# A change to a kernel

A Trainium2 kernel in raw Bass. Each change is traced through the code before it is run; then its result is given, and at the end why.

## The inputs

From the reference program:

~~~python
kernel_name = 'mk_xattn_seq_d1_seqx_r8_48d724'
~~~

The reference program's inputs, by name, type and shape:

~~~text
x: float32 [8, 256, 128]
ctx_768: float32 [8, 1601, 96]
L0_xattn_wq1: float32 [128, 1024]
L0_xattn_wk1: float32 [128, 1024]
L0_xattn_wv1: float32 [128, 1024]
L0_xattn_wo1: float32 [1024, 128]
L0_xattn_bo1: float32 [128]
L0_xattn_g1: float32 [128]
L0_xattn_b1: float32 [128]
L0_xattn_wq2: float32 [128, 1024]
L0_xattn_wk2: float32 [96, 1024]
L0_xattn_wv2: float32 [96, 1024]
L0_xattn_wo2: float32 [1024, 128]
L0_xattn_bo2: float32 [128]
L0_xattn_g2: float32 [128]
L0_xattn_b2: float32 [128]
L0_xattn_w_ff1: float32 [128, 1024]
L0_xattn_b_ff1: float32 [1024]
L0_xattn_w_ff2: float32 [512, 128]
L0_xattn_b_ff2: float32 [128]
L0_xattn_g3: float32 [128]
L0_xattn_b3: float32 [128]
~~~

## The kernel

This version passes the check below. Parts that the changes do not touch are left out, as marked.

~~~python
from contextlib import ExitStack
import concourse.bass as bass
from concourse import mybir
F32 = mybir.dt.float32
F32R = mybir.dt.float32r
ACT = mybir.ActivationFunctionType
ALU = mybir.AluOpType
AX = mybir.AxisListType
P = 128
AUG = 96
EPS = 1e-5
PAIR = 2
NSB = 3
NPS = 4
LEAD_PE = 3
LEAD_ACT = 2
LEAD_DVE = 1
class Shapes:
    def __init__(self, x, ctx, wq, wff1):
        self.B, self.SQ, self.D = x.shape
        _, self.SK, self.DC = ctx.shape
# ... lines 22 to 44 left out
        self.ahead = ahead
        self.nq = nq
        self.mx_groups = mx_groups
# ... lines 48 to 56 left out
class Pair:
    def __init__(self, b, bs, hp, np_):
        self.b, self.bs, self.hp, self.np_ = b, bs, hp, np_
        self.g = b * np_ + hp
    def next(self, n, last_b):
        if self.hp + n < self.np_:
            return Pair(self.b, self.bs, self.hp + n, self.np_)
        if last_b:
            return None
        return Pair(self.b + 1, self.bs + 1, self.hp + n - self.np_, self.np_)
def build(nc, x, ctx, w, out):
    sh = Shapes(x, ctx, w["wq1"], w["w_ff1"])
    B, SQ, D, H, NP_, QT, W, CT, DC = sh.B, sh.SQ, sh.D, sh.H, sh.NP, sh.QT, sh.W, sh.CT, sh.DC
    NSLAB, HC, FC, HD = sh.NSLAB, sh.HC, sh.FC, sh.HD
# ... lines 71 to 75 left out
    SELF = Stage("self", QT, [P] * QT, P, P, 4, 4, 2, 0, [0, 1, 2, 0, 1, 2, 0, 1])
    CROSS = Stage("cross", CT, [P] * (CT - 1) + [sh.CLAST], DC + 1, DC, 2, 4, 16, 4,
                  [t % NSB for t in range(CT)] + [(t + 1) % NSB for t in range(CT)])
    STAGES = (SELF, CROSS)
    with ExitStack() as stack:
# ... lines 81 to 85 left out
        xs = sb("xs", [P, NSLAB, D])
        z = sb("z", [P, 2, 4, D])
# ... lines 88 to 98 left out
        bo = sb("bo", [P, 3, D])
        bff1 = sb("bff1", [P, 2 * FC])
        raw = sb("raw", [P, 3, HD])
        wo = sb("wo", [P, HC, D])
        wt = sb("wt", [P, 3, HC, P])
        a_hi = sb("a_hi", [P, H, P], F32R)
        a_lo = sb("a_lo", [P, H, P], F32R)
        bm = sb("bm", [P, H, D + 2])
# ... lines 107 to 110 left out
        craw = sb("craw", [P, CT, DC])
        ct_hi = sb("ct_hi", [DC + 1, 2, SKP], F32R)
        ct_lo = sb("ct_lo", [DC + 1, 2, SKP], F32R)
        cn_hi = sb("cn_hi", [P, 2, CT, DC + 2], F32R)
        cn_lo = sb("cn_lo", [P, 2, CT, DC + 2], F32R)
# ... lines 116 to 124 left out
        o_sum = sb("o_sum", [P, QT, D])
        o_sb = sb("o_sb", [P, PAIR, QT, D])
        w1_hi = sb("w1_hi", [P, 2 * sh.FF], F32R)
        w1_lo = sb("w1_lo", [P, 2 * sh.FF], F32R)
        w2 = sb("w2", [P, FC, D])
        banks = [stack.enter_context(nc.psum_tensor(f"bank{i}", [P, 512], F32)) for i in range(8)]
        s_ps = banks[0:3]
        u_ps = banks[3]
        mx_ps = banks[4:6]
# ... lines 134 to 140 stand in the diff
            sem(n) for n in ("x_in", "x0_in", "bias_in", "consts", "ctx_in", "stored"))
        w_in = [sem(f"w{c}_in") for c in "qkv"]
        wo_in, ff_in, mt_made, mt_step, bias_added = (
            sem(n) for n in ("wo_in", "ff_in", "mt_made", "mt_step", "bias_added"))
        w_ready, w_hi, w_act, w_dve, bm_set, ones_set = (
            sem(n) for n in ("w_ready", "w_hi", "w_act", "w_dve", "bm_set", "ones_set"))
        wff_ready, wff_hi, wff_lo = sem("wff_ready"), sem("wff_hi"), sem("wff_lo")
        LN = ("var_ready", "rstd_made", "stat_step", "row_step", "z_made", "zt_ready")
        S = {}
        for st in STAGES:
            S[st.name] = {n: sem(f"{st.name}_{n}") for n in (
                "scores_ready", "exp_done", "plo_done", "pv_done", "q_ready", "qhi_done", "qlo_done",
                "mx_ready", "mx_read", "negm_ready", "u_copied", "out_ready", "rden_made",
                "out_read", "half_added", "pair_added", "batch_added", "zhi_done", "zlo_done", "chi_done", "vhi_done",
                "vlo_done") + LN}
        for st in STAGES:
            S[st.name]["mrow_in"] = [sem(f"{st.name}_mrow_in{k}") for k in range(st.nq)]
        FFN = {n: sem(f"ff_{n}") for n in LN}
# ... lines 159 to 161 left out
        def pairs(eng, st, body):
            def batch(b, bs, last):
                for hp in range(NP_):
                    body(Pair(b, bs, hp, NP_), last)
            batch(0, 0, False)
            with eng.Fori(0, (B - 2) // 2) as i:
                for k in range(2):
                    batch(i * 2 + (1 + k), 1 + k, False)
            batch(B - 1, B - 1, True)
        def ahead_pairs(st):
            return [Pair(0, 0, n, NP_) for n in range(st.ahead)]
        def tile_ahead(st, pr, t, n, last):
            nxt = pr.next((t + n) // st.nt, last)
            return (nxt, (t + n) % st.nt) if nxt else None
        def first_tiles(st, n):
            return [(Pair(0, 0, i // st.nt, NP_), i % st.nt) for i in range(n)]
        def needs_prep(st, pr, last):
# ... lines 179 to 184 stand in the diff
            steps = [[] for _ in range(st.nt)]
            nxt = pr.next(st.ahead, last)
            prep = needs_prep(st, pr, last)
            if st is SELF:
                before = pr.next(st.ahead - 1, last)
                if before:
                    steps[0].append(("mx", (before, range(1, 2))))
                if nxt:
                    steps[0].append(("q", None))
                steps[0].append(("scale", 2))
                if nxt:
                    steps[1].append(("mx", (nxt, range(0, 1))))
                if prep:
                    steps[1].append(("z", None))
                steps[1].append(("out", None))
                return steps, nxt
            first = isinstance(pr.g, int) and pr.g == 0
            n0, n1 = (7, CT) if first else (1, 9) if prep else (1, CT)
            if first:
                for k in range(6):
                    steps[k].append(("mx", (pr.next(1, last), share(k, 6))))
            if nxt:
                steps[n0 - 1].append(("q", None))
                for k in range(n0, n1):
                    steps[k].append(("mx", (nxt, share(k - n0, n1 - n0))))
            steps[2].append(("out", None))
            steps[3].append(("scale", 1))
            if prep:
                steps[4].append(("z", None))
                for k in range(4):
                    steps[9 + k].append(("prep", range(k, k + 1)))
            return steps, nxt
        CGROUPS = [range(0, 4), range(4, 8), range(8, 12), range(12, CT)]
# ... lines 218 to 224 stand in the diff
            return sum(by_act(i) for i in range(fill + 1))
        def dve_count(fill):
            return fill + 1 - act_count(fill)
        def width(n):
            return (len(CGROUPS[n]) - 1) * P + (sh.CLAST if n == len(CGROUPS) - 1 else P)
        def heads(t, half, odd, c):
            return t[:, 8 * half + odd:8 * half + odd + 7:2, 0:c]
        def fill_bank(fill):
            return s_ps[fill % NSB]
        def fill_view(fill, c, rows=P):
            return fill_bank(fill)[0:rows, 0:4 * c].rearrange("p (h c) -> p h c", h=4)
        t_ps = [s_ps[2], u_ps, o_ps, m_ps]
        gate_ps = [s_ps[0], mx_ps[0]]
        lin_ps = [s_ps[1], mx_ps[1]]
        ff2_ps = [s_ps[2], u_ps]
        def ffx(c):
            t = wt[:, 0:2].rearrange("p a c d -> p (a c d)") if c % 2 == 0 else raw[:, 1:3].rearrange("p a c -> p (a c)")
# ... lines 242 to 249 left out
        def mrows(sp, st):
            s = S[st.name]
            def row(pr):
                if st is SELF:
                    sp.wait_ge(s["mx_read"], mx_count(st, pr) + st.mx_groups)
# ... lines 255 to 260 left out
            def body(pr, last):
                if st is CROSS and pr.hp == 0 and not last:
# ... lines 263 to 265 left out
                nxt = pr.next(st.ahead, last)
                if nxt:
                    row(nxt)
            for pr in ahead_pairs(st):
# ... lines 270 to 272 left out
        def _(sp):
            for i, n in enumerate(("wq1", "wk1", "wv1")):
                sp.dma_start(raw[:, i, :], w[n]).then_inc(w_in[i], 16)
            sp.dma_start(wo[:], w["wo1"].rearrange("(c p) d -> p c d", p=P)).then_inc(wo_in, 16)
            sp.dma_start(xs[:, QT:], x[1:B].rearrange("b (t p) d -> p (b t) d", p=P)).then_inc(x_in, 16)
            load_context(sp, 0)
            sp.wait_ge(w_ready, 6)
            for i, n in enumerate(("wq2", "wk2", "wv2")):
                sp.dma_start(raw[0:w[n].shape[0], i, :], w[n]).then_inc(w_in[i], 16)
            sp.wait_ge(w_ready, NWG)
            sp.dma_start(wo[:], w["wo2"].rearrange("(c p) d -> p c d", p=P)).then_inc(wo_in, 16)
            mrows(sp, SELF)
            sp.wait_ge(w_ready, NWG + 6)
# ... lines 286 to 306 left out
        def _(pool):
# ... lines 308 to 312 left out
            def add_pairs(st):
# ... lines 314 to 316 left out
                def body(pr, last):
                    if st is CROSS and needs_prep(st, pr, last):
                        if not (isinstance(pr.b, int) and pr.b == 0):
                            pool.wait_ge(s["pv_done"], pr.b * (NP_ * CT))
# ... lines 321 to 323 left out
                    if last and st is SELF and pr.hp == 5:
                        power(S["cross"], 0, 0, QT)
                    if last and st is CROSS and pr.hp == NP_ - 1:
                        for c in range(3):
                            power(FFN, c, c % 2, 4)
                    pool.wait_ge(s["out_read"], pr.g + 1)
                    if pr.hp == 0:
                        if not (isinstance(pr.b, int) and pr.b == 0):
                            pool.wait_ge(s["batch_added"], pr.b)
                        n = STAGES.index(st)
                        before = bo[:, n:n + 1, :].to_broadcast([P, QT, D])
# ... lines 335 to 350 left out
            g.memset(bm[:], 0.0).then_inc(bm_set, 1)
            pool.wait_ge(bm_set, 1)
            g.memset(bm[AUG:AUG + 1, :, D:D + 1], 1.0).then_inc(bm_set, 1)
            g.memset(ct_hi[AUG:AUG + 1].bitcast(F32), 1.0).then_inc(ones_set, 1)
            pool.wait_ge(ones_set, 1)
            g.memset(cn_hi[:, :, :, DC:DC + 2].bitcast(F32), 1.0).then_inc(ones_set, 1)
            g.memset(cn_lo[:, :, :, DC:DC + 2].bitcast(F32), 0.0).then_inc(ones_set, 1)
            pool.wait_ge(consts, 5)
            power(S["self"], 0, 0, QT)
            pool.wait_ge(bias_in, 64)
            add_pairs(SELF)
            pool.wait_ge(S["self"]["pair_added"], B * NP_)
            g.memset(bm[AUG:AUG + 1, :, 0:D], 0.0).then_inc(bm_set, 1)
            pool.wait_ge(bm_set, 3)
            add_pairs(CROSS)
            for c in range(4):
                if c == 0:
                    power(FFN, 3, 1, 4)
                pool.wait_ge(FFN["z_made"], c + 1)
                v = xs[:, 4 * c:4 * c + 4, :]
                g.tensor_tensor(out=v, in0=v, in1=bo[:, 2:3, :].to_broadcast([P, 4, D]),
                                op=ALU.add).then_inc(bias_added, 1)
        @block.scalar
        def _(act):
            def copy(dst, src):
                return nc.scalar.activation(dst, src, ACT.Copy)
            def context_groups(groups, b, kp):
                s = S["cross"]
                for n in groups:
                    fill = b * (16 * NP_ + 4) + n
# ... lines 381 to 389 stand in the diff
                    if i < 6 and by_act(fill):
                        m, k = i // 2, i % 2
                        c = P if m == 0 else rows
                        copy(wt[:, m, 4 * k:4 * k + 4, 0:c], fill_view(fill, c)).then_inc(w_act, 1)
# ... lines 394 to 403 stand in the diff
                        step()
            def scale_out(s, g):
                act.wait_ge(s["rden_made"], g + 1)
                act.wait_ge(s["pair_added"], count(g))
                for hh, bank in enumerate((o_ps, m_ps)):
                    for j in range(QT):
                        i = nc.scalar.activation(o_sb[:, hh, j, :], bank[:, j * (D + 2):j * (D + 2) + D], ACT.Copy,
                                                 scale=rden[:, QT * hh + j:QT * hh + j + 1])
                i.then_inc(s["out_read"], 1)
            def z_parts(st, b, kp):
                s = S[st.name]
                act.wait_ge(s["zt_ready"], b + 1)
                i = copy(zt_hi[:, kp, :], q_bank[st][:, 0:SQ])
                if st is SELF:
                    i = copy(zn_hi[:, kp, :, :], z[:, kp, 0:QT, :])
                i.then_inc(s["zhi_done"], 1)
            def attention(st):
                s = S[st.name]
                def queries(pr):
                    act.wait_ge(s["q_ready"], pr.g + 1)
                    copy(q_hi[0:st.qrows, pr.hp % st.nq, :], q_bank[st][0:st.qrows, :]).then_inc(s["qhi_done"], 1)
                def u_copy(g, k):
                    act.wait_ge(s["pv_done"], (g + 1) * st.nt)
                    act.wait_ge(s["out_ready"], count(g - 1))
                    copy(u_sb[0:st.drows, k, :], u_ps[0:st.drows, :]).then_inc(s["u_copied"], 1)
                def exponentials(pr, t):
# ... lines 430 to 432 left out
                    nc.scalar.activation(p_32[0:kr, k, :], s_ps[bank][0:kr, :], ACT.Exp, scale=SCALE)
                    nc.scalar.activation(p_hi[0:kr, k, :], s_ps[bank][0:kr, :], ACT.Exp,
                                         scale=SCALE).then_inc(s["exp_done"], 1)
                def body(pr, last):
                    steps, nxt = plan(st, pr, last)
                    for t in range(st.nt):
                        if t == 0 and not (isinstance(pr.g, int) and pr.g == 0):
                            u_copy(pr.g - 1, (pr.hp - 1) % 2)
                        ahead = tile_ahead(st, pr, t, LEAD_ACT, last)
                        if ahead:
                            exponentials(*ahead)
                        for what, arg in steps[t]:
                            if what == "z":
                                z_parts(st, pr.b + 1, (pr.bs + 1) % 2)
                            if what == "prep":
                                context_groups(arg, pr.b + 1, (pr.bs + 1) % 2)
                            if what == "q":
# ... lines 450 to 457 stand in the diff
                if st is SELF:
                    scale_out(s, B * NP_ - 2)
                u_copy(B * NP_ - 1, (NP_ - 1) % 2)
            for i in (1, 2, 3):
                act.dma_start(gcol[:, i - 1:i], w[f"g{i}"].rearrange("(p o) -> p o", o=1)).then_inc(gb_in[i - 1], 16)
# ... lines 463 to 465 left out
            for i, n in enumerate(("bo1", "bo2", "b_ff2")):
                act.dma_start(bo[:, i, :], w[n].rearrange("(o d) -> o d", o=1).to_broadcast([P, D])).then_inc(bias_in, 16)
# ... lines 468 to 470 left out
            weights(0, {Z_AFTER: z_first(SELF)})
            attention(SELF)
            weights(1, {LAST_AFTER: [lambda: scale_out(S["self"], B * NP_ - 1)], Z_AFTER: z_first(CROSS)})
            attention(CROSS)
            for k in range(2):
                act.wait_ge(wff_ready, k + 1)
                copy(w1_hi[:, k * 512:(k + 1) * 512], s_ps[k][:]).then_inc(wff_hi, 1)
            def high(c):
                act.wait_ge(FFN["zt_ready"], c + 1)
                copy(q_hi[:, c, :], t_ps[c][:]).then_inc(ffz_hi, 1)
            high(0)
            scale_out(S["cross"], B * NP_ - 1)
# ... lines 483 to 493 left out
        def _(dve):
            v = nc.vector
            def context_groups(groups, b, kp):
                s = S["cross"]
                for n in groups:
                    dve.wait_ge(s["chi_done"], b * 4 + n + 1)
                    cols = slice(CGROUPS[n][0] * P, CGROUPS[n][0] * P + width(n))
                    i = v.tensor_tensor(out=ct_lo[0:DC, kp, cols], in0=mx_ps[n % 2][0:DC, 0:width(n)],
                                        in1=ct_hi[0:DC, kp, cols].bitcast(F32), op=ALU.subtract)
# ... lines 503 to 511 stand in the diff
                            m, k = i // 2, i % 2
# ... lines 513 to 528 stand in the diff
                        step()
            def make_mt(parts):
                dve.wait_ge(consts, 3)
                for k, i in parts:
                    dve.wait_ge(gb_in[i], 32)
                    v.tensor_scalar(mt[:, k, :], fold[:], gcol[:, i:i + 1], None, ALU.mult).then_inc(mt_step, 1)
                for k, i in parts:
                    dve.wait_ge(mt_step, k + 1)
                    col = mt[:, k, AUG:AUG + 1]
                    if k == 1:
                        ins = v.memset(col, 0.0)
                    else:
                        ins = v.tensor_copy(col, bcol[:, i:i + 1])
                    ins.then_inc(mt_made, 1)
            def row_tiles(b):
                return [xs[:, bass.ds(b * QT + i, 1), :].rearrange("p o d -> p (o d)") for i in range(QT)]
            def ln_stats(s, tiles, c, k):
                n = len(tiles)
                for i in range(n):
                    v.bn_stats(stats[:, k, i, :], tiles[i]).then_inc(s["stat_step"], 1)
                dve.wait_ge(s["stat_step"], c * (2 * n) + n)
                v.tensor_copy(veps[:, k, 0:1], stats[:, k, 0, 0:1])
                for i in range(n):
                    v.bn_aggr(mv[:, k, i, :], stats[:, k, i, :]).then_inc(s["stat_step"], 1)
                dve.wait_ge(s["stat_step"], c * (2 * n) + 2 * n)
                v.tensor_scalar(veps[:, k, 0:n], mv[:, k, 0:n, 1], EPS, None, ALU.add).then_inc(s["var_ready"], 1)
# ... lines 555 to 562 left out
            def z_parts(st, b, kp):
                s = S[st.name]
# ... lines 565 to 567 left out
                if st is SELF:
# ... lines 569 to 571 left out
            def denominators(st, g):
                s = S[st.name]
                dve.wait_ge(s["out_ready"], g + 1)
                for hh, bank in enumerate((o_ps, m_ps)):
                    den = bank[:, 0:QT * (D + 2)].rearrange("p (j c) -> p j c", j=QT)[:, :, D:D + 1]
                    i = v.reciprocal(rden[:, QT * hh:QT * hh + QT].rearrange("p (j o) -> p j o", o=1), den)
                i.then_inc(s["rden_made"], 1)
            def add_batch(st, b):
                s = S[st.name]
                dve.wait_ge(s["pair_added"], (b + 1) * NP_)
                rows = xs[:, bass.ds(b * QT, QT), :]
                v.tensor_tensor(out=rows, in0=o_sum[:], in1=rows, op=ALU.add).then_inc(s["batch_added"], 1)
            def next_norm(st, hp, t):
                if st is SELF and (hp, t) == (6, 1):
                    ln_stats(S["cross"], row_tiles(0), 0, 0)
                if st is CROSS and hp == NP_ - 1:
                    if t == 4:
                        ln_stats(FFN, chunk_tiles(0), 0, 0)
                    if t == 5:
                        ln_stats(FFN, chunk_tiles(1), 1, 1)
                    if t == 6:
                        ln_rows(FFN, chunk_tiles(0), 0, 0)
                    if t == 7:
                        ln_rows(FFN, chunk_tiles(1), 1, 1)
                    if t == 8:
                        ln_stats(FFN, chunk_tiles(2), 2, 0)
            def attention(st):
                s = S[st.name]
                def queries(pr):
                    k = pr.hp % st.nq
                    dve.wait_ge(s["qhi_done"], pr.g + 1)
                    v.tensor_tensor(out=q_lo[0:st.qrows, k, :], in0=q_bank[st][0:st.qrows, :],
                                    in1=q_hi[0:st.qrows, k, :].bitcast(F32), op=ALU.subtract).then_inc(s["qlo_done"], 1)
                def maxima(pr, groups, mx=mx_banks[st]):
                    k = pr.hp % st.nq
                    for n in groups:
                        dve.wait_ge(s["mx_ready"], mx_count(st, pr) + n + 1)
                        if n == 0:
                            dve.wait_ge(s["mrow_in"][k], count(pr.g // st.nq * 64))
                        if st is SELF:
                            src = mx[n % len(mx)][:].rearrange("p (j k) -> p j k", j=QT)
                            v.tensor_reduce(negm[:, k, QT * n:QT * n + QT], src, AX.X, ALU.max,
                                            negate=True).then_inc(s["mx_read"], 1)
                        else:
                            v.tensor_reduce(mxp[:, k, n // 4, n % 4:n % 4 + 1], mx[n % len(mx)][:, 0:MXW[n % 4]],
                                            AX.X, ALU.max).then_inc(s["mx_read"], 1)
                    if st is CROSS and n == st.mx_groups - 1:
                        dve.wait_ge(s["mx_read"], mx_count(st, pr) + n + 1)
                        v.tensor_reduce(negm[:, k, :], mxp[:, k], AX.X, ALU.max, negate=True).then_inc(s["negm_ready"], 1)
# ... lines 621 to 625 left out
                def body(pr, last):
                    steps, nxt = plan(st, pr, last)
                    for t in range(st.nt):
                        ahead = tile_ahead(st, pr, t, LEAD_DVE, last)
                        if ahead:
                            low_part(*ahead)
                        for what, arg in steps[t]:
                            if what == "z":
                                z_parts(st, pr.b + 1, (pr.bs + 1) % 2)
                            if what == "prep":
                                context_groups(arg, pr.b + 1, (pr.bs + 1) % 2)
                            if what == "q":
                                queries(nxt)
                            if what == "mx":
                                maxima(*arg)
                            if what == "out" and not (isinstance(pr.g, int) and pr.g == 0):
                                denominators(st, pr.g - 1)
                        if t == 0 and pr.hp == 2 and not (isinstance(pr.b, int) and pr.b == 0):
                            add_batch(st, pr.b - 1)
                        if t == 1 and pr.hp == 1 and not last:
                            ln_stats(s, row_tiles(pr.b + 1), pr.b + 1, (pr.bs + 1) % 2)
                        if t == 1 and pr.hp == 2 and not last:
# ... lines 648 to 666 stand in the diff
            def chunk_tiles(c):
                return [xs[:, 4 * c + i, :] for i in range(4)]
            def feed_forward():
                for k in range(2):
                    dve.wait_ge(wff_hi, k + 1)
                    cols = slice(k * 512, (k + 1) * 512)
                    v.tensor_tensor(out=w1_lo[:, cols], in0=s_ps[k][:], in1=w1_hi[:, cols].bitcast(F32),
                                    op=ALU.subtract).then_inc(wff_lo, 1)
# ... lines 675 to 689 stand in the diff
                gated(3)
                ff_add(2)
                ff_add(3)
            def low(c):
                dve.wait_ge(ffz_hi, c + 1)
# ... lines 695 to 702 left out
                                           scalar=bff1[:, f:f + 1], in1=p_32[:, f % 2, :],
                                           op0=ALU.add, op1=ALU.mult).then_inc(act_done, 1)
            def ff_add(c):
                dve.wait_ge(ff2_ready, c + 1)
                dve.wait_ge(bias_added, c + 1)
# ... lines 708 to 716 stand in the diff
            dve.wait_ge(x_in, 16)
            attention(SELF)
            ln_rows(S["cross"], row_tiles(0), 0, 0)
            weights(1, {LAST_AFTER: [lambda: denominators(SELF, B * NP_ - 1)],
                        SUM_AFTER: [lambda: add_batch(SELF, B - 1)],
                        Z_AFTER: [lambda: z_parts(CROSS, 0, 0)]})
            dve.wait_ge(S["self"]["batch_added"], B)
            attention(CROSS)
            feed_forward()
        @block.tensor
        def _(pe):
            mm = nc.tensor.matmul
            def three(dst, k_hi, k_lo, m_hi, m_lo, first=True, last=True):
                mm(dst, k_hi, m_hi, start=first, stop=False)
                mm(dst, k_hi, m_lo, start=False, stop=False)
                return mm(dst, k_lo, m_hi, start=False, stop=last)
            def context_groups(groups, b, kp):
                s = S["cross"]
                for n in groups:
                    if n == 0:
                        pe.wait_ge(ctx_in, (b + 1) * 32)
                    fill = b * (16 * NP_ + 4) + n
                    pe.wait_ge(s["mx_read"], count(fill - 1))
                    for t in CGROUPS[n]:
# ... lines 741 to 758 stand in the diff
                    for step in after.get(i, ()):
                        step()
                for m in range(3):
                    pe.wait_ge(w_in[m], 16 * (n + 1))
                    r, c = (P, P) if m == 0 else (rows, rows)
                    by = (mt[:, (0, 1, 0)[m], :] if n == 0 else mt[:, 2, :] if m == 0 else ident[0:DC, 0:DC])
                    for k in range(2):
                        fill = NWG * n + 2 * m + k
                        bank_free(fill)
                        for i in range(4):
                            ins = mm(fill_view(fill, c)[:, i, :], raw[0:r, m, (4 * k + i) * P:(4 * k + i + 1) * P], by,
# ... lines 770 to 794 stand in the diff
                pe.wait_ge(s["qlo_done"], n_queries)
                if st is CROSS:
                    pe.wait_ge(s["out_read"], n_out)
                for j in range(QT):
                    ins = nc.tensor.transpose(q_bank[st][:, j * P:(j + 1) * P], z[:, kp, j, :], ident[:])
                ins.then_inc(s["zt_ready"], 1)
            def outputs(st, g, hp, n_queries):
                s = S[st.name]
                pe.wait_ge(s["u_copied"], g + 1)
                pe.wait_ge(s["out_read"], count(g))
                if st is CROSS:
                    pe.wait_ge(s["qlo_done"], n_queries)
                for hh, bank in enumerate((o_ps, m_ps)):
                    h = hp * PAIR + hh
                    for j in range(QT):
                        c = hh * SQ + j * P
# ... lines 811 to 816 stand in the diff
                    if st is SELF:
                        c = slice(t * P, (t + 1) * P)
                        return zt_hi[:, kp, c], zt_lo[:, kp, c]
                    c = slice(t * P, t * P + st.krows[t])
                    return ct_hi[:, kp, c], ct_lo[0:DC, kp, c]
                def queries(pr):
                    kp = pr.bs % 2
                    if pr.hp < st.ahead:
                        pe.wait_ge(s["zlo_done"], pr.b + 1)
                    pe.wait_ge(s["qlo_done"], count(pr.g))
                    if st is CROSS:
                        pe.wait_ge(s["out_read"], count(pr.g - st.ahead - 1))
                    for hh in range(PAIR):
                        dst = q_bank[st][0:st.qrows, hh * SQ:(hh + 1) * SQ]
                        h = pr.hp * PAIR + hh
                        ah, al = a_hi[:, h, 0:st.qrows], a_lo[:, h, 0:st.qrows]
                        zh, zl = zt_hi[:, kp, :], zt_lo[:, kp, :]
                        ins = three(dst, ah, al, zh, zl)
                    ins.then_inc(s["q_ready"], 1)
                def maxima(pr, groups, mx=mx_banks[st]):
                    kp, k = pr.bs % 2, pr.hp % st.nq
                    for n in groups:
                        if n == 0:
                            pe.wait_ge(s["qhi_done"], pr.g + 1)
                            if st is CROSS:
                                pe.wait_ge(s["mx_read"], mx_count(st, Pair(pr.b, 0, 0, NP_)))
                        pe.wait_ge(s["mx_read"], count(mx_count(st, pr) + n + 1 - len(mx)))
                        if st is SELF:
                            for j in range(QT):
                                c = (QT * n + j) * P
                                ins = mm(mx[n % len(mx)][:, j * SQ:(j + 1) * SQ], q_hi[:, k, c:c + P], zt_hi[:, kp, :],
                                         start=True, stop=True)
                        else:
                            c, x0, xw = n // 4 * P, MX0[n % 4], MXW[n % 4]
                            ins = mm(mx[n % len(mx)][:, 0:xw], q_hi[0:DC, k, c:c + P], ct_hi[0:DC, kp, x0:x0 + xw],
                                     start=True, stop=True)
                        ins.then_inc(s["mx_ready"], 1)
                def scores(pr, t):
# ... lines 855 to 859 left out
                    if d <= NSB:
                        pe.wait_ge(s["exp_done"], count(pr.g * st.nt + t - d + 1))
                    dst = s_ps[st.bank(pr.hp, t)][0:kr, :]
                    kh, kl = key_parts(kp, t)
                    r = st.drows
                    mm(dst, kh, q_hi[0:r, k, :], start=True, stop=False)
                    mm(dst, kh[0:st.qrows], q_lo[0:st.qrows, k, :], start=False, stop=False)
                    mm(dst, kl, q_hi[0:st.qrows, k, :], start=False, stop=True).then_inc(s["scores_ready"], 1)
                def values(pr, t):
                    kp, k, kr = pr.bs % 2, st.slot(pr.hp, t), st.krows[t]
                    if t == 0:
                        pe.wait_ge(s["u_copied"], count(pr.g))
                        if st is CROSS and pr.hp == 0:
                            pe.wait_ge(s["vlo_done"], 2 * pr.b + 2)
                    pe.wait_ge(s["plo_done"], pr.g * st.nt + t + 1)
                    if st is SELF:
                        vh, vl = zn_hi[:, kp, t, :], zn_lo[:, kp, t, :]
                    else:
                        vh, vl = cn_hi[0:kr, kp, t, 0:DC + 1], cn_lo[0:kr, kp, t, 0:DC + 1]
                    three(u_ps[0:st.drows, :], vh, vl, p_hi[0:kr, k, :], p_lo[0:kr, k, :],
                          t == 0, t == st.nt - 1).then_inc(s["pv_done"], 1)
                def body(pr, last):
                    steps, nxt = plan(st, pr, last)
                    for t in range(st.nt):
                        ahead = tile_ahead(st, pr, t, LEAD_PE, last)
                        if ahead:
                            scores(*ahead)
                        after = []
                        for what, arg in steps[t]:
                            if what == "z":
                                z_transposed(st, pr.b + 1, (pr.bs + 1) % 2, nxt.g + 1, pr.g)
                            if what == "prep":
                                context_groups(arg, pr.b + 1, (pr.bs + 1) % 2)
                            if what == "q":
                                queries(nxt)
                            if what == "mx":
                                maxima(*arg)
                            if what == "out" and not (isinstance(pr.g, int) and pr.g == 0):
                                args = (pr.g - 1, (pr.hp - 1) % NP_, nxt.g + 1 if nxt else B * NP_)
                                if st is SELF:
                                    after = [args]
                                else:
                                    outputs(st, *args)
# ... lines 903 to 921 stand in the diff
            def feed_forward():
                pe.wait_ge(ff_in, 32)
                pe.wait_ge(S["cross"]["exp_done"], B * NP_ * CT)
                for k in range(2):
                    mm(s_ps[k][:], mt[:, 3, :], raw[:, 0, k * 512:(k + 1) * 512],
                       start=True, stop=True).then_inc(wff_ready, 1)
                transposed(0)
                outputs(CROSS, B * NP_ - 1, NP_ - 1, B * NP_)
# ... lines 930 to 941 left out
            def transposed(c):
                pe.wait_ge(FFN["z_made"], c + 1)
                if c >= 2:
                    pe.wait_ge(S["cross"]["out_read"], B * NP_)
                for i in range(4):
                    ins = nc.tensor.transpose(t_ps[c][:, i * P:(i + 1) * P], z[:, c % 2, i, :], ident[:])
                ins.then_inc(FFN["zt_ready"], 1)
# ... lines 949 to 955 left out
            def second(c):
                pe.wait_ge(act_done, FC * (c + 1))
                pe.wait_ge(ff_added, count(c - 1))
                for j in range(4):
                    for f in range(FC):
# ... lines 961 to 977 stand in the diff
          "w_ff1", "b_ff1", "w_ff2", "b_ff2", "g3", "b3")
def kernel(**inputs):
    import numpy as np
    import concourse.bacc as bacc
# ... lines 982 to 992 left out
~~~

## The check

Each version is built for the chip and then run in the instruction-level simulator with its race detector on. The run must end, and the outputs must be finite and agree with the reference within bounds. A version can fail by a data race, a semaphore race, a deadlock, NaN or inf, wrong values, a read of memory that it has not written, or a refusal by the build. The simulator fills memory that was never written with NaN and refuses most reads of bytes that still belong to an earlier tile.

## Change 1, to the kernel above

~~~diff
--- before.py
+++ after.py
@@ -134,7 +134,7 @@
         o_ps = banks[6]
         m_ps = banks[7]
         mx_banks = {SELF: mx_ps[0:1], CROSS: mx_ps}
-        FIRST_MX = {SELF: (mx_ps[0], m_ps), CROSS: (mx_ps[0], mx_ps[1], o_ps, s_ps[2])}
+        FIRST_MX = {SELF: (mx_ps[0], m_ps), CROSS: (mx_ps[0], mx_ps[1], o_ps, u_ps)}
         q_bank = {SELF: mx_ps[1], CROSS: m_ps}
         gb_in = [sem(f"gb{i}_in") for i in (1, 2, 3)]
         x_in, x0_in, bias_in, consts, ctx_in, stored = (
@@ -179,6 +179,16 @@
             return not last and pr.hp + st.ahead + 1 == NP_
         def mx_count(st, pr):
             return pr.g * st.mx_groups + (pr.b + 1) * st.mx_per_batch
+        def start(st):
+            p = [Pair(0, 0, n, NP_) for n in range(4)]
+            if st is SELF:
+                return [("q", p[0]), ("b", 0), ("q", p[1]), ("mx", (p[0], range(2))), ("b", 1), ("q", p[2]),
+                        ("mx", (p[1], range(2))), ("b", 2), ("q", p[3]), ("mx", (p[2], range(2))), ("b", 3),
+                        ("mx", (p[3], range(1)))]
+            steps = [("q", p[0])]
+            for k in range(4):
+                steps += [("b", k), ("mx", (p[0], share(k, 4)))]
+            return steps + [("q", p[1])]
         def share(k, n):
             return range(16 * k // n, 16 * (k + 1) // n)
         def plan(st, pr, last):
@@ -218,7 +228,7 @@
         NWG = 14
         ACT_FILLS = (1, 3, 5, 11, 13)
         CTX_AFTER = {1: 0, 3: 1, 5: 2, 7: 3}
-        LAST_AFTER, SUM_AFTER, Z_AFTER = 1, 6, 9
+        LAST_AFTER, SUM_AFTER, Z_AFTER = 1, 5, 7
         def by_act(fill):
             return fill % NWG in ACT_FILLS
         def act_count(fill):
@@ -381,9 +391,15 @@
                     act.wait_ge(s["mx_ready"], fill + 1)
                     cols = slice(CGROUPS[n][0] * P, CGROUPS[n][0] * P + width(n))
                     copy(ct_hi[0:DC, kp, cols], mx_ps[n % 2][0:DC, 0:width(n)]).then_inc(s["chi_done"], 1)
+            def b_product(n, k):
+                fill, rows = NWG * n + 10 + k, P if n == 0 else DC
+                if by_act(fill):
+                    act.wait_ge(w_ready, fill + 1)
+                    act.wait_ge(bm_set, 2 + n)
+                    copy(heads(bm, k % 2, k // 2, D)[0:rows], fill_view(fill, D, rows)).then_inc(w_act, 1)
             def weights(n, after):
                 rows = P if n == 0 else DC
-                for i in range(NWG):
+                for i in range(NWG - 4):
                     fill = NWG * n + i
                     if by_act(fill) or 6 <= i < 10:
                         act.wait_ge(w_ready, fill + 1)
@@ -394,10 +410,6 @@
                     if 6 <= i < 10:
                         odd, half = (i - 6) // 2, (i - 6) % 2
                         copy(heads(a_hi, half, odd, rows), fill_view(fill, rows)).then_inc(w_hi, 1)
-                    if i >= 10 and by_act(fill):
-                        act.wait_ge(bm_set, 2 + n)
-                        odd, half = (i - 10) // 2, (i - 10) % 2
-                        copy(heads(bm, half, odd, D)[0:rows], fill_view(fill, D, rows)).then_inc(w_act, 1)
                     if n and i in CTX_AFTER:
                         context_groups([CTX_AFTER[i]], 0, 0)
                     for step in after.get(i, ()):
@@ -450,8 +462,11 @@
                                 queries(nxt)
                             if what == "scale" and not (isinstance(pr.g, int) and pr.g < arg):
                                 scale_out(s, pr.g - arg)
-                for pr in ahead_pairs(st):
-                    queries(pr)
+                for what, arg in start(st):
+                    if what == "q":
+                        queries(arg)
+                    if what == "b":
+                        b_product(STAGES.index(st), arg)
                 for pr, t in first_tiles(st, LEAD_ACT):
                     exponentials(pr, t)
                 pairs(act, st, body)
@@ -503,9 +518,15 @@
                     if n == len(CGROUPS) - 1:
                         i = v.tensor_copy(ct_hi[0:DC, kp, sh.SK:sh.SK + 1], mx_ps[n % 2][0:DC, width(n) - 1:width(n)])
                     i.then_inc(s["mx_read"], 1)
+            def b_product(n, k):
+                fill, rows = NWG * n + 10 + k, P if n == 0 else DC
+                if not by_act(fill):
+                    dve.wait_ge(bm_set, 2 + n)
+                    dve.wait_ge(w_ready, fill + 1)
+                    v.tensor_copy(heads(bm, k % 2, k // 2, D)[0:rows], fill_view(fill, D, rows)).then_inc(w_dve, 1)
             def weights(n, after):
                 rows = P if n == 0 else DC
-                for i in range(NWG):
+                for i in range(NWG - 4):
                     fill = NWG * n + i
                     if not by_act(fill):
                         if i < 6:
@@ -513,16 +534,11 @@
                             c = P if m == 0 else rows
                             dve.wait_ge(w_ready, fill + 1)
                             v.tensor_copy(wt[:, m, 4 * k:4 * k + 4, 0:c], fill_view(fill, c)).then_inc(w_dve, 1)
-                        elif i < 10:
+                        else:
                             odd, half = (i - 6) // 2, (i - 6) % 2
                             dve.wait_ge(w_hi, 4 * n + i - 6 + 1)
                             v.tensor_tensor(out=heads(a_lo, half, odd, rows), in0=fill_view(fill, rows),
                                             in1=heads(a_hi, half, odd, rows).bitcast(F32), op=ALU.subtract).then_inc(w_dve, 1)
-                        else:
-                            odd, half = (i - 10) // 2, (i - 10) % 2
-                            dve.wait_ge(bm_set, 2 + n)
-                            dve.wait_ge(w_ready, fill + 1)
-                            v.tensor_copy(heads(bm, half, odd, D)[0:rows], fill_view(fill, D, rows)).then_inc(w_dve, 1)
                     if n and i in CTX_AFTER:
                         context_groups([CTX_AFTER[i]], 0, 0)
                     for step in after.get(i, ()):
@@ -648,19 +664,13 @@
                             ln_rows(s, row_tiles(pr.b + 1), pr.b + 1, (pr.bs + 1) % 2)
                         if last:
                             next_norm(st, pr.hp, t)
-                if st is SELF:
-                    queries(Pair(0, 0, 0, NP_))
-                    for pr in ahead_pairs(st):
-                        nxt = pr.hp + 1
-                        if nxt < st.ahead:
-                            queries(Pair(0, 0, nxt, NP_))
-                            maxima(pr, range(2), FIRST_MX[st])
-                        else:
-                            maxima(pr, range(1), FIRST_MX[st])
-                else:
-                    queries(Pair(0, 0, 0, NP_))
-                    maxima(Pair(0, 0, 0, NP_), range(st.mx_groups), FIRST_MX[st])
-                    queries(Pair(0, 0, 1, NP_))
+                for what, arg in start(st):
+                    if what == "q":
+                        queries(arg)
+                    if what == "b":
+                        b_product(STAGES.index(st), arg)
+                    if what == "mx":
+                        maxima(*arg, FIRST_MX[st])
                 for pr, t in first_tiles(st, LEAD_DVE):
                     low_part(pr, t)
                 pairs(dve, st, body)
@@ -675,15 +685,15 @@
                 low(0)
                 denominators(CROSS, B * NP_ - 1)
                 low(1)
-                add_batch(CROSS, B - 1)
-                dve.wait_ge(S["cross"]["batch_added"], B)
-                ln_stats(FFN, chunk_tiles(3), 3, 1)
                 gated(0)
                 ln_rows(FFN, chunk_tiles(2), 2, 0)
                 gated(1)
                 low(2)
+                add_batch(CROSS, B - 1)
+                dve.wait_ge(S["cross"]["batch_added"], B)
+                ln_stats(FFN, chunk_tiles(3), 3, 1)
+                ff_add(0)
                 ln_rows(FFN, chunk_tiles(3), 3, 1)
-                ff_add(0)
                 gated(2)
                 low(3)
                 ff_add(1)
@@ -708,9 +718,9 @@
                 r = xs[:, 4 * c:4 * c + 4, :]
                 v.tensor_tensor(out=r, in0=ff2_ps[c % 2][:].rearrange("p (j d) -> p j d", j=4), in1=r,
                                 op=ALU.add).then_inc(ff_added, 1)
+            make_mt(((0, 0), (1, 0)))
             dve.wait_ge(x0_in, 16)
             ln_stats(S["self"], row_tiles(0), 0, 0)
-            make_mt(((0, 0), (1, 0)))
             ln_rows(S["self"], row_tiles(0), 0, 0)
             weights(0, {Z_AFTER: [lambda: z_parts(SELF, 0, 0)]})
             make_mt(((2, 1), (3, 2)))
@@ -741,18 +751,18 @@
                         kr, o = CROSS.krows[t], (t - CGROUPS[n][0]) * P
                         ins = nc.tensor.transpose(mx_ps[n % 2][0:DC, o:o + kr], craw[0:kr, t, :], ident[0:kr, 0:kr])
                     ins.then_inc(s["mx_ready"], 1)
+            def bank_free(fill):
+                if fill >= NSB:
+                    if by_act(fill - NSB):
+                        pe.wait_ge(w_act, act_count(fill - NSB))
+                    else:
+                        pe.wait_ge(w_dve, dve_count(fill - NSB))
             def weights(n, after):
                 rows = P if n == 0 else DC
                 pe.wait_ge(mt_made, 2 if n == 0 else 4)
                 pe.wait_ge(consts, 3)
                 if n:
                     pe.wait_ge(S["self"]["exp_done"], B * NP_ * QT)
-                def bank_free(fill):
-                    if fill >= NSB:
-                        if by_act(fill - NSB):
-                            pe.wait_ge(w_act, act_count(fill - NSB))
-                        else:
-                            pe.wait_ge(w_dve, dve_count(fill - NSB))
                 def others(i):
                     if n and i in CTX_AFTER:
                         context_groups([CTX_AFTER[i]], 0, 0)
@@ -770,25 +780,31 @@
                                      start=True, stop=True)
                         ins.then_inc(w_ready, 1)
                         others(2 * m + k)
-                pe.wait_ge(wo_in, 16 * (n + 1))
-                for what in ("a", "b"):
-                    for k in range(4):
-                        odd, half = k // 2, k % 2
-                        fill = NWG * n + (6 if what == "a" else 10) + k
-                        bank_free(fill)
-                        pe.wait_ge(w_act, act_count(NWG * n + 5))
-                        pe.wait_ge(w_dve, dve_count(NWG * n + 5))
-                        r = slice(64 * odd, 64 * odd + 64)
-                        for i in range(4):
-                            c = 4 * half + i
-                            if what == "a":
-                                ins = mm(fill_view(fill, rows)[:, i, :], wt[r, 0, c, :], wt[r, 1, c, 0:rows],
-                                         start=True, stop=True)
-                            else:
-                                ins = mm(fill_view(fill, D, rows)[:, i, :], wt[r, 2, c, 0:rows], wo[r, c, :],
-                                         start=True, stop=True)
-                        ins.then_inc(w_ready, 1)
-                        others((6 if what == "a" else 10) + k)
+                for k in range(4):
+                    fill = NWG * n + 6 + k
+                    bank_free(fill)
+                    pe.wait_ge(w_act, act_count(NWG * n + 5))
+                    pe.wait_ge(w_dve, dve_count(NWG * n + 5))
+                    odd, half = k // 2, k % 2
+                    r = slice(64 * odd, 64 * odd + 64)
+                    for i in range(4):
+                        c = 4 * half + i
+                        ins = mm(fill_view(fill, rows)[:, i, :], wt[r, 0, c, :], wt[r, 1, c, 0:rows],
+                                 start=True, stop=True)
+                    ins.then_inc(w_ready, 1)
+                    others(6 + k)
+            def b_product(n, k):
+                fill, rows = NWG * n + 10 + k, P if n == 0 else DC
+                if k == 0:
+                    pe.wait_ge(wo_in, 16 * (n + 1))
+                bank_free(fill)
+                odd, half = k // 2, k % 2
+                r = slice(64 * odd, 64 * odd + 64)
+                for i in range(4):
+                    c = 4 * half + i
+                    ins = mm(fill_view(fill, D, rows)[:, i, :], wt[r, 2, c, 0:rows], wo[r, c, :],
+                             start=True, stop=True)
+                ins.then_inc(w_ready, 1)
             def z_transposed(st, b, kp, n_queries, n_out):
                 s = S[st.name]
                 pe.wait_ge(s["z_made"], b + 1)
@@ -811,6 +827,9 @@
                         ins = mm(bank[:, j * (D + 2):(j + 1) * (D + 2)], u_sb[0:st.drows, hp % 2, c:c + P], bm[0:st.drows, h, :],
                                  start=True, stop=True)
                 ins.then_inc(s["out_ready"], 1)
+            def weights_copied(n):
+                pe.wait_ge(w_act, act_count(NWG * (n + 1) - 1))
+                pe.wait_ge(w_dve, dve_count(NWG * (n + 1) - 1))
             def attention(st):
                 s = S[st.name]
                 def key_parts(kp, t):
@@ -903,19 +922,14 @@
                         values(pr, t)
                         for g, hp, n_queries in after:
                             outputs(st, g, hp, n_queries)
-                if st is SELF:
-                    queries(Pair(0, 0, 0, NP_))
-                    for pr in ahead_pairs(st):
-                        nxt = pr.hp + 1
-                        if nxt < st.ahead:
-                            queries(Pair(0, 0, nxt, NP_))
-                            maxima(pr, range(2), FIRST_MX[st])
-                        else:
-                            maxima(pr, range(1), FIRST_MX[st])
-                else:
-                    queries(Pair(0, 0, 0, NP_))
-                    maxima(Pair(0, 0, 0, NP_), range(st.mx_groups), FIRST_MX[st])
-                    queries(Pair(0, 0, 1, NP_))
+                for what, arg in start(st):
+                    if what == "q":
+                        queries(arg)
+                    if what == "b":
+                        b_product(STAGES.index(st), arg)
+                    if what == "mx":
+                        maxima(*arg, FIRST_MX[st])
+                weights_copied(STAGES.index(st))
                 for pr, t in first_tiles(st, LEAD_PE):
                     scores(pr, t)
                 pairs(pe, st, body)
@@ -961,17 +975,12 @@
                         ins = mm(ff2_ps[c % 2][:, j * D:(j + 1) * D], ffx(c)[:, f * 512 + j * P:f * 512 + (j + 1) * P],
                                  w2[:, f, :], start=f == 0, stop=f == FC - 1)
                 ins.then_inc(ff2_ready, 1)
-            def weights_copied(n):
-                pe.wait_ge(w_act, act_count(NWG * (n + 1) - 1))
-                pe.wait_ge(w_dve, dve_count(NWG * (n + 1) - 1))
             weights(0, {Z_AFTER: [lambda: z_transposed(SELF, 0, 0, 0, 0)]})
-            weights_copied(0)
             attention(SELF)
             def z_first():
                 pe.wait_ge(S["self"]["out_read"], B * NP_)
                 z_transposed(CROSS, 0, 0, 0, 0)
             weights(1, {LAST_AFTER: [lambda: outputs(SELF, B * NP_ - 1, NP_ - 1, B * NP_)], Z_AFTER: [z_first]})
-            weights_copied(1)
             attention(CROSS)
             feed_forward()
 _NAMES = ("wq1", "wk1", "wv1", "wo1", "bo1", "g1", "b1", "wq2", "wk2", "wv2", "wo2", "bo2", "g2", "b2",
~~~

### Trace

1. Hunks in order.
- `FIRST_MX[CROSS]`: fourth bank `s_ps[2]` (bank 2) becomes `u_ps` (bank 3).
- New `start(st)`: interleaves queries, b-products and first maxima.
- `SUM_AFTER` 6 to 5, `Z_AFTER` 9 to 7, `LAST_AFTER` stays 1.
- ACT: `b_product`; `weights` stops at i = 9; attention opens with `start`. Touches `bm`, `s_ps`, `w_act`.
- DVE: the same, with `w_dve`; maxima follow `start`.
- DVE feed-forward: `add_batch`, `ln_stats(FFN, ..., 3, 1)` and `ff_add(0)` are moved.
- DVE: `make_mt` for mt 0 and 1 goes before the first `ln_stats`.
- PE: `bank_free` is hoisted; `weights` issues fills 0 to 9; `b_product` issues 10 to 13.
- PE: `weights_copied` moves from before `attention` to after the `start` loop.

2. Sequence of `start`. SELF has `ahead` 4 and two max groups. The old order was q0, q1, mx0, q2, mx1, q3, mx2, mx3 (one group). With the b entries removed the new list gives the same. CROSS gives q0, groups 0-3, 4-7, 8-11, 12-15 by `share(k, 4)`, then q1. The n == 0 and n == 15 branches each fire once. All three engines walk one list, so increments and waits pair up.

3. Does `u_ps` in `FIRST_MX[CROSS]` collide? PE group 3 writes bank 3. Its previous reader is ACT's last SELF `u_copy`; PE `outputs(SELF, B*NP-1)` waited `pe.wait_ge(s["u_copied"], g + 1)` in `weights(1)`. Group 7 waits `mx_read` through `count(mx_count + n + 1 - len(mx))`, with len 4. Afterwards, CROSS `values` at t = 0 writes bank 3 after `pe.wait_ge(s["plo_done"], ...)`. DVE issues that `low_part` after its maxima, whose last reduction is preceded by `dve.wait_ge(s["mx_read"], mx_count(st, pr) + n + 1)` for all 16 groups. Closed.

4. Do b-products collide in `s_ps`? For n = 0, fills 10, 11, 12, 13 use banks 1, 2, 0, 1. `bank_free(10)` waits fill 7 (DVE), 11 waits 8, 12 waits 9, 13 waits 10. For n = 1, fills 24 to 27 use banks 0, 1, 2, 0, and wait for 21 to 24. Scores follow `weights_copied(STAGES.index(st))`, which waits the counts through fill 13 or 27. `FIRST_MX[CROSS]` no longer has bank 2. Closed.

5. Are `wt` and `wo` safe for the b-products? `wt[r, 2, ...]` comes from fills 4 and 5; PE already waited `act_count(NWG*n+5)` and `dve_count(NWG*n+5)` in fills 6 to 9. `wo` is covered by `pe.wait_ge(wo_in, 16 * (n + 1))` at k = 0. SP reloads `wo` only at `w_ready` 14, which fill 13 reaches. SP blocks there before `mrows(SELF)`, but the DVE wait on `mrow_in` for g = 0..3 is `count(0)`, so no circle forms.

6. What now orders `a_hi` and `a_lo` before the first queries? They were covered by `weights_copied(0)` ahead of `attention(SELF)`. That call is now after the `start` loop, and `start(SELF)` begins with `("q", p[0])`. PE `queries(p0)` has the waits `pe.wait_ge(s["zlo_done"], pr.b + 1)`, i.e. zlo_done >= 1, and `pe.wait_ge(s["qlo_done"], count(pr.g))`, i.e. count(0), and neither mentions `w_hi` or `w_dve`. It reads `a_hi[:, h, ...]` and `a_lo[:, h, ...]` for h = 0 and h = 1.

7. Who writes head 1? `heads(t, half, odd, c)` selects `8*half + odd` with step 2. Fill 6 (odd 0, half 0): heads 0, 2, 4, 6. Fill 7: 8 to 14, even. Fill 8 (odd 1, half 0): heads 1, 3, 5, 7. Fill 9: 9 to 15, odd. So head 1 comes from fill 8: ACT copies it to `a_hi` and increments `w_hi` to 3; DVE waits `w_hi` >= 3 and subtracts into `a_lo`.

8. Does `zlo_done` = 1 imply fill 8 is done? DVE's `weights(0, {Z_AFTER: [lambda: z_parts(SELF, 0, 0)]})` runs `z_parts` in the after-hook of i = 7, so the DVE stream is fill 6 subtract, fill 7 subtract, `z_parts`, fill 8 subtract, fill 9 subtract. On ACT, `z_first(SELF)` is likewise hooked at 7, before its fill 8 copy. With the old value 9 the signal would have followed fill 9 on both engines; with 7 it precedes fills 8 and 9. The inner lines of DVE `z_parts` are left out, but its place in the loop is printed, and it completes the z signal that `queries` waits for.

9. Does a PE bank wait cover it? PE stream: fill 7, `z_transposed`, fill 8 with `bank_free` on fill 5, fill 9 with `bank_free` on fill 6, then `queries(p0)`. The first wait naming fill 8 is `bank_free(11)` in `b_product(0, 1)`, after q0 and even after q1. The `dve_count(5)` waits in fills 6 to 9 are too small. So PE's moving and stationary reads for h = 1 have no order against ACT's write of `a_hi[:, 1]` and DVE's write of `a_lo[:, 1]`. The Trainium skill's architecture overview says engines run in parallel and synchronize only through semaphores, so no other ordering exists.

10. Does `queries(p1)` do better? It reads heads 2 and 3; head 3 is fill 8 too. Its extra barriers are b0's `wo_in` wait and b0's `bank_free(10)`, which waits fill 7's DVE count. Its `qlo_done` >= 1 wait, though, comes from DVE `queries(p0)`, which DVE issues after fill 9, so q1 is ordered behind the `a_lo` writes. Only the first query of the stage is exposed.

11. CROSS repeats the pattern: `zlo_done` of CROSS is signalled at i = 7, and fill 22 fills the odd heads 1 to 7. `queries(p0)` on PE waits `out_read` with a negative argument, thus nothing. There the bytes still hold SELF's matrices, so a lost race would also give wrong numbers.

12. `bm`: `b_product(n, k)` on ACT and DVE waits `bm_set` >= 2 + n. PE `outputs` read `bm` only in `body`, after `weights_copied`. For n = 1, the Pool memset that makes `bm_set` 3 follows `pair_added` B*NP, hence all SELF outputs were read. Closed.

13. `Z_AFTER` 7 and `CTX_AFTER[7]` = 3 share a trip. All engines run the context group first, then z. `z_first` waits SELF `out_read` B*NP, produced by ACT at i = 1. No circle.

14. Feed-forward: Pool at c = 0 runs `power(FFN, 3, 1, 4)` before `bias_added` reaches 1. DVE issues `ln_stats(FFN, ..., 3, 1)` before `ff_add(0)`, so Pool is fed. `stat_step` order stays 0, 1, 2, 3. `add_batch(CROSS, B - 1)` is still before the statistics of chunk 3, with `batch_added` waited between. No fault appears in the printed lines; PE's order here is partly left out. The moved `make_mt` keeps its `consts`, `gb_in` and `mt_step` waits.

15. Weighing: the only fault found is step 9's missing order between PE's first `queries` and the fill 8 writers of `a_hi` and `a_lo`, met first in SELF and present on every schedule as an absent edge. If the read comes early it would also see never-written bytes, but the unordered pair itself is what a race detector would be expected to report. The forecast is a data race.

Verdict before the run: it fails with a data race (chance of passing: 7 in 100).

### Result

The version failed with a data race.

~~~text
RaceCondition: Single-core race (core 0)
READ(a_hi) without proper synchronization with prior op WRITE(a_hi) which is Activation instruction #19, but this READ is only synchronized with Activation instructions through #18.
Prior Instruction I-1177 : ACT Activation wait:S[w_ready]>=9 out=[dt.float32r@a_hi_set+128:[[2048, 128], [256, 4], [1, 128]]] in=[dt.float32@bank2_set:[[512, 128], [1, 512]], 0, 1, 0] func=ActivationFunctionType.Copy  update:S[w_hi]++1
Current Instruction I-9363 :  PE Matmult out=[dt.float32@bank5_set+256:[[512, 128], [1, 256]]] in=[dt.float32r@zt_hi_set:[[512, 128], [1, 256]], dt.float32r@a_hi_set+128:[[2048, 128], [1, 128]]] start_tensor_calc=True stop_tensor_calc=False tile_size=(128, 128) tile_position=(0, 0) 
~~~

## Trying a fix

Step 9 found this. PE I-9363 reads `a_hi` at offset 128, head 1; ACT I-1177, instruction #19, writes it under `w_ready` >= 9, fill 8, while PE is ordered only through #18. Waits through fill 9 before both `start` loops also cover step 11's CROSS case.

~~~diff
--- before.py
+++ after.py
@@ -923,4 +923,6 @@
                         for g, hp, n_queries in after:
                             outputs(st, g, hp, n_queries)
+                pe.wait_ge(w_hi, 4 * (STAGES.index(st) + 1))
+                pe.wait_ge(w_dve, dve_count(NWG * STAGES.index(st) + 9))
                 for what, arg in start(st):
                     if what == "q":
~~~

`w_hi` reaches 4 and 8 after the `a_hi` copies; `w_dve` reaches `dve_count(9)` = 7 and `dve_count(23)` = 16 after the `a_lo` writes. PE has issued fill 9 or 23 by then, and no writer needs PE's first query, so no circle forms. Later increments follow the counted ones in engine order. The residual risk is a second fault in left-out lines or the moved feed-forward calls; a pass is likely. Chance of passing: 90 in 100.

The patched version passed the check.

The run confirms that waits through fill 9, or 23 in CROSS, close the race in the simulator; the patched version was not run on a chip. The patch cures the fault. The `w_hi` wait is redundant, since DVE's fill 9 subtract already waits for it, and was not tested alone. Given up is a small overlap: the first query reads heads 0 and 1, so fill 8 would do. PE's `queries` is another place.

## Why change 1 failed

The rule is that engines order each other only through semaphores; it comes from the Trainium skill's architecture overview. Before the change, `weights_copied(0)` stood ahead of `attention(SELF)`, with `w_dve` at `dve_count(13)` = 9, and the z signal followed fill 9.

A chip has the same unordered pair, so it could read unfinished weights; a harmful interleaving there was not run.

The trace in hindsight. Steps 6 to 9 decided it; the `a_lo` pair with DVE in step 9 is not in the message. Step 9's "moving and stationary reads for h = 1" is false: `a_hi` and `a_lo` are only the stationary operand, and the moving one is `zt_hi` or `zt_lo`. Step 12's "only in `body`" is false: `outputs` is also called from the `LAST_AFTER` hook of `weights(1)` and from `feed_forward`. Both calls still follow the matching `weights_copied`, so its conclusion stands. Step 11's CROSS twin was not reached by the message; the patched version closes it through `dve_count(NWG * STAGES.index(st) + 9)`. Its "thus nothing" rests on `count`, whose body is left out. Step 8 rests partly on the left-out inside of `z_parts`, and step 14 on left-out PE feed-forward lines. The pass settles the closed doubts for the simulator only.

To carry over. When a blanket wait is moved later or a readiness signal is raised earlier, list every buffer that a consumer now ahead of that wait, or released by that signal, reads. For each slice, find a remaining wait that orders the read after its last writer, directly or through another engine's wait.
